# Transformer block: layer norm, 16-head attention, FP8-style quantised feed-forward, residual

A Trainium2 kernel in raw Bass, and a series of changes to it. Each change is traced through the code, then its result is given.

The kernel normalises 4096 rows, projects q and k in 512-column chunks, splits them into three bf16 parts kept in DRAM, and then loops over 16 heads. For each head, `scores` on `pe` fills two PSUM banks per group (three groups rotate), `exps` on `act` turns each group into probabilities in a ring of 12 `probs` slots, and `weighted_sum` on `pe` accumulates values and row sums. The first pass shifts the scores by a maximum sampled over `AK` keys plus headroom. If a sum overflows, a flag makes every engine run the pass `second` with true maxima. Counting semaphores such as `st_done`, `exp_done`, `pv_done`, `misc_full` and `misc_free` order the engines, with start values such as `EXP_0` added so that early waits pass.

## The inputs

The reference program's inputs, by name, type and shape:

~~~text
L0_attn_query: float32 [1, 4096, 256]
L0_attn_mask: int32 [2, 512]
L0_attn_q_w: float32 [256, 256]
L0_attn_q_b: float32 [256]
L0_attn_k_w: float32 [256, 256]
L0_attn_k_b: float32 [256]
L0_attn_v_w: float32 [256, 256]
L0_attn_v_b: float32 [256]
L0_attn_out_w: float32 [256, 256]
L0_attn_out_b: float32 [256]
L0_ffn_weight: float32 [256, 256]
L0_ffn_bias: float32 [256]
~~~

## The kernel

This version passes the check below. Parts that the changes do not touch are left out, as marked.

~~~python
from contextlib import ExitStack
import concourse.bass as bass
from concourse import mybir
ALU = mybir.AluOpType
ACT = mybir.ActivationFunctionType
AX = mybir.AxisListType
F32 = mybir.dt.float32
BF16 = mybir.dt.bfloat16
I32 = mybir.dt.int32
P = 128
HEADS = 16
EPS = 1e-5
FP8_MAX = 448.0
FP8_MIN_NORMAL = 2.0 ** -6
ROUND_TO_3_BITS = 1.5 * 2.0 ** 20
EXPONENT_BITS = 0x7F800000
PARTS = 3
TERMS = 6
OVERFLOW_MARGIN = 2.0 ** 10
HEADROOM = 16.0
LEAD = 3
WIDE = 2
BUFS = 3
RING = 12
VCOLS = 32
def program(nc, x, wq, bq, wk, bk, wv, bv, wo, bo, wf, bf, out):
    _, S, D = x.shape
    DH = D // HEADS
    KD = D // P
    NT = S // P
    CHUNK = 512
    CT = CHUNK // P
    NCH = S // CHUNK
    QB = 4
    UQ = QB * CHUNK
    UNITS = S // UQ
    KT = S // P
    STEPS = UNITS * KT
    UT = UQ // P
    KROWS = TERMS * DH
    STACK = KROWS + PARTS
    UT4 = QB * KT
    UE = -(-UT4 // WIDE)
    HT, HE = UNITS * UT4, UNITS * UE
    AK = 64
    SCALE = float(DH) ** -0.5
    NH1 = HEADS + 1
    assert (KD, UNITS, DH, TERMS * DH, RING % WIDE) == (2, 2, 16, 96, 0)
    q_dram = nc.dram_tensor("q_parts", [PARTS, NH1 * DH, S], BF16, kind="Internal").ap()
    k_dram = nc.dram_tensor("k_parts", [PARTS, NH1 * DH, S], BF16, kind="Internal").ap()
    xnT_dram = nc.dram_tensor("xnT_copy", [P, KD, S], F32, kind="Internal").ap()
    with ExitStack() as ctx:
        def sb(name, shape, dt=F32):
            return ctx.enter_context(nc.sbuf_tensor(name, shape, dt))
        def sem(name):
            return ctx.enter_context(nc.semaphore(name))
# ... lines 57 to 62 left out
        bv_sb = sb("bv_sb", [P, 2, D])
        bo_sb = sb("bo_sb", [P, 2, D])
        bf_sb = sb("bf_sb", [P, 2, D])
        ident = sb("ident", [P, P])
        ident_bf = sb("ident_bf", [P, P], BF16)
        ones = sb("ones", [P, 1])
        zeros = sb("zeros", [P, 1])
        table_pad = sb("table_pad", [P, 1])
        stats = sb("stats", [P, 8, 6])
        ln = sb("ln", [P, 6, 8])
        amax = sb("amax", [P, 2, 8])
        amax_all = sb("amax_all", [P, 2])
        fscale = sb("fscale", [P, 2, 4])
        out_scale = sb("out_scale", [P, 1])
        parts = [sb(f"parts{i}", [P, PARTS, CHUNK], BF16) for i in range(4)]
        q_st = sb("q_st", [STACK, S], BF16)
        k_st = sb("k_st", [STACK, S], BF16)
        v_st = sb("v_st", [P, KT, VCOLS])
        probs = sb("probs", [P, RING * CHUNK])
        xnc = [probs[:, i * CT * D:(i + 1) * CT * D].rearrange("p (t d) -> p t d", t=CT) for i in range(2)]
        xnTc = [probs[:, (2 + i) * CT * D:(3 + i) * CT * D].rearrange("p (k c) -> p k c", k=KD) for i in range(2)]
        xnT_again = [probs[:, i * CT * D:(i + 1) * CT * D].rearrange("p (k c) -> p k c", k=KD) for i in range(4)]
        mcol = sb("mcol", [P, UT])
        mpart = sb("mpart", [P, S // CHUNK])
        neg = sb("neg", [P, P // UT, UT], BF16)
        neg_full = sb("neg_full", [P, UT])
        neg_rest = sb("neg_rest", [P, UT])
        neg_row = sb("neg_row", [PARTS * UT, P], BF16)
        o_sb = sb("o_sb", [P, CHUNK])
        o_junk = sb("o_junk", [P, CHUNK])
        o_inf = sb("o_inf", [P, UNITS * HEADS])
        rden = sb("rden", [P, UT])
        all_ok = sb("all_ok", [P, 2])
        flag = sb("flag", [1, 1], I32)
        rest = [o_sb, o_junk]
        xq = w_sb["f"][:, :, :].rearrange("p k n -> p (k n)")
        qt = [sb("qt0", [P, CHUNK]), sb("qt1", [P, CHUNK]), o_junk]
# ... lines 100 to 106 left out
        banks = ctx.enter_context(nc.psum_tensor("banks", [P, 8, CHUNK], F32))
# ... lines 108 to 148 left out
        class Pass:
            def __init__(self, tag, full):
                self.full = full
                self.q_in = [sem(f"{tag}_q_in{i}") for i in range(2)]
# ... lines 153 to 169 left out
        SAVES = 32 * 4 + 16 * 4
# ... lines 171 to 174 left out
        FIRST_MAX = {4: (0,), 5: (1,), 6: (2, 3)}
        def term(o, par):
            return 2 + 2 * par + o, parts[2 * par + o]
        def saved_before(cc, second_half):
            if second_half:
                return cc * 16 + (SAVED_0 + 32 * 4)
            return cc * 32 + SAVED_0
        def exp_of(tile):
            u, r = divmod(tile, UT4)
            return u * UE + r // WIDE, r % WIDE, min(WIDE, UT4 - r // WIDE * WIDE)
        def banks_user(e):
            return BUFS if e >= BUFS else e + HE - ((HE - 1 - e) // BUFS * BUFS + e)
        def ring_user(tile):
            u, r = divmod(tile, UT4)
            r -= RING
            if r < 0:
                u, r = u - 1, r + RING
                r += (UT4 - 1 - r) // RING * RING
            return u * KT + r // QB
# ... lines 194 to 198 left out
        def _(sp):
            wn = {"q": wq, "k": wk, "v": wv, "o": wo, "f": wf}
            def load_w(n):
                sp.dma_start(w_sb[n][:, :, :], wn[n].rearrange("(k p) n -> p k n", p=P)).then_inc(w_in[n], 16)
            def load_x(t0, t1, s):
                sp.dma_start(x_all[:, t0:t1, :], x_v[:, t0:t1, :]).then_inc(s, 16)
# ... lines 205 to 229 left out
            for c in (first, second):
                sp.sem_inc(c.exp_done, EXP_0)
                sp.sem_inc(c.pv_done, PV_0)
                sp.sem_inc(c.acc_free, ACC_0)
            def save_parts(n, cc, par, half):
                cols = bass.ds(n * CHUNK, CHUNK)
                for o in range(2):
                    dram = (q_dram, k_dram)[o]
                    if o or half:
                        sp.wait_ge(lo_done, n * 2 + (LO_0 + o + 1 + half * 2 * NCH))
                    buf = parts[2 * par + o]
                    sp.dma_start(dram[:, half * P:(half + 1) * P, cols].rearrange("a r c -> r a c"),
                                 buf[:, :, :]).then_inc(parts_saved[2 * par + o], 16)
                    if half == 0:
                        sp.dma_start(dram[:, HEADS * DH:NH1 * DH, cols].rearrange("a r c -> r a c"),
                                     buf[0:DH, :, :]).then_inc(parts_saved[2 * par + o], 16)
            with sp.Fori(0, NCH // 2) as cc:
                for par in range(2):
                    n = cc * 2 + par
                    sp.wait_ge(lo_done, n * 2 + (LO_0 + 1))
                    sp.dma_start(xnT_dram[:, :, bass.ds(n * CHUNK, CHUNK)], xnTc[par][:, :, :]
                                 ).then_inc(xT_saved[par], 16)
                    save_parts(n, cc, par, 0)
            def load_xT(n):
                sp.dma_start(xnT_again[n % 4][:, :, :], xnT_dram[:, :, n * CHUNK:(n + 1) * CHUNK]
                             ).then_inc(xT_back[n % 4], 16)
            for n in range(4):
                sp.wait_ge(xT_saved[n % 2], SAVED_0 + 16 * (NCH // 2))
                if n < 2:
                    sp.wait_ge(turned, 2 * (NCH - 1 + n))
                else:
                    sp.wait_ge(v_mm, 2 * (NCH - 1 + n - 2))
                load_xT(n)
            for i in range(4):
                sp.wait_ge(parts_saved[i], SAVED_0 + 32 * 4)
            def load_q(c, head, u):
                rows, cols = bass.ds(head * DH, DH), slice(u * UQ, (u + 1) * UQ)
                at = 0
                for a in (3, 2, 1):
                    for i in range(a):
                        sp.dma_start(q_st[at:at + DH, cols], q_dram[i, rows, cols]).then_inc(c.q_in[u], 16)
                        at += DH
            def load_k(c, head, half):
                rows, cols = bass.ds(head * DH, DH), slice(half * (S // 2), (half + 1) * (S // 2))
                for at, i in enumerate((0, 0, 0, 1, 1, 2)):
                    sp.dma_start(k_st[at * DH:(at + 1) * DH, cols], k_dram[i, rows, cols]).then_inc(c.k_in[half], 16)
            def load_rows(c, u, count):
                sp.wait_ge(c.row_ready, count)
                for i in range(PARTS):
                    sp.dma_start(q_st[KROWS + i:KROWS + i + 1, u * UQ:(u + 1) * UQ]
                                 .rearrange("o (t c) -> o t c", c=P),
                                 neg_row[i * UT:(i + 1) * UT, :]).then_inc(c.row_in[u], 16)
            def load_first_head(c):
                for u in range(2):
                    load_k(c, 0, u)
                    load_q(c, 0, u)
            load_first_head(first)
            for n in range(NCH):
                if n + 4 < NCH:
                    sp.wait_ge(qk_done, 2 * (NCH + n + 1))
                    load_xT(n + 4)
                if n == NCH - 1:
                    load_rows(first, 0, 1)
                save_parts(n, n // 2, n % 2, 1)
            for i in range(4):
                sp.wait_ge(parts_saved[i], SAVED_0 + SAVES)
            def attend(c):
                if c.full:
                    load_first_head(c)
                    load_rows(c, 0, 1)
                with sp.Fori(0, HEADS) as h:
                    nxt = sp.snap(h + 1)
                    if not c.full:
                        sp.wait_ge(xq_used, h + 1)
                        half_cols = xnT_dram.rearrange("p k s -> p (k s)")
                        sp.dma_start(xq, half_cols[:, bass.ds(h * CHUNK, CHUNK)]).then_inc(xq_in, 16)
                    load_rows(c, 1, h * 2 + 2)
                    sp.wait_ge(c.st_done, h * HE + UE)
                    load_q(c, nxt, 0)
                    sp.wait_ge(c.st_done, h * HE + (exp_of(UT4 + UT4 // 2 - 1)[0] + 1))
                    load_k(c, nxt, 0)
                    if not c.full:
                        load_rows(c, 0, h * 2 + 3)
                    sp.wait_ge(c.st_done, h * HE + HE)
                    load_k(c, nxt, 1)
                    load_q(c, nxt, 1)
                    if c.full:
                        load_rows(c, 0, h * 2 + 3)
                for u in range(2):
                    sp.wait_ge(c.q_in[u], 16 * TERMS * NH1)
                    sp.wait_ge(c.k_in[u], 16 * TERMS * NH1)
# ... lines 321 to 334 left out
        def _(pool):
            count = [0]
            def constant(ins):
                count[0] += 1
                ins.then_inc(consts, 1)
                pool.wait_ge(consts, count[0])
            constant(pool.memset(ident[:, :], 0.0))
            constant(pool.affine_select(out=ident[:, :], in_=ident[:, :], compare_op=ALU.not_equal, fill=1.0, base=0,
                                        pattern=[[-1, P]], channel_multiplier=1))
            constant(pool.tensor_copy(ident_bf[:, :], ident[:, :]))
            constant(pool.memset(v_st[:, :, :], 0.0))
            constant(pool.memset(v_st[:, :, DH:DH + 1], 1.0))
            constant(pool.memset(k_st[KROWS:STACK, :], 1.0))
            constant(pool.memset(ones[:, :], 1.0))
            constant(pool.memset(zeros[:, :], 0.0))
            constant(pool.memset(neg[:, :, :], 0.0))
            def stage_chunk(n, par):
                pool.tensor_copy(xnc[par][:, :, :], xn_all[:, bass.ds(n * CT, CT), :]).then_inc(xnc_ready, 1)
            def low(n, par):
                for o in range(2):
                    pool.wait_ge(mid_done, n * 2 + (o + 1))
                    buf = term(o, par)[1]
                    pool.tensor_tensor(buf[:, 2, :], rest[o][:, :], buf[:, 1, :], ALU.subtract).then_inc(lo_done, 1)
            pool.wait_ge(xn_ready, 1)
            for par in range(2):
                stage_chunk(par, par)
            with pool.Fori(0, NCH // 2 - 1) as cc:
                for par in range(2):
                    n = cc * 2 + par
                    pool.wait_ge(turned, n * 2 + 2)
                    pool.wait_ge(xn_ready, cc + 2)
                    stage_chunk(n + 2, par)
                    low(n, par)
            for par in range(2):
                low(NCH - 2 + par, par)
            RMAX = bass.bass_isa.ReduceOp.max
            pool.wait_ge(amax_ready, 1)
            pool.partition_all_reduce(amax_all[:, :], amax[:, :, 7], P, RMAX).then_inc(amax_shared, 1)
            with pool.Fori(0, NCH // 2) as cc:
                for par in range(2):
                    low(cc * 2 + (NCH + par), par)
            pool.wait_ge(v_done, V_0 + 2 * NCH)
            def attend(c):
                with pool.Fori(0, HEADS) as h:
                    for half in range(2):
                        pool.wait_ge(c.pv_done, h * STEPS + (PV_0 - STEPS) + KT + (half + 1) * (KT // 2))
                        rows = slice(half * (KT // 2), (half + 1) * (KT // 2))
                        pool.tensor_copy(v_st[:, rows, 0:DH], v_all[:, rows, bass.ds(h * DH, DH)]
                                         ).then_inc(c.v_in[half], 1)
            attend(first)
            pool.wait_ge(flag_ready, 1)
            ok = pool.value_load(flag[0:1, 0:1], min_val=0, max_val=P)
            with pool.If(ok < P):
                attend(second)
                pool.wait_ge(pass2_end, 3)
            with pool.Fori(0, NT // 4) as g:
                pool.wait_ge(c_turned, g + 1)
                pool.tensor_copy(cx[:, :, :], ctx_all[:, bass.ds(g * 4, 4), :]).then_inc(cx_ready, 1)
        @block.scalar
        def _(act):
            def root(g):
                act.wait_ge(var_ready, g + 1)
                act.activation(ln[:, 1, :], ln[:, 0, :], ACT.Sqrt).then_inc(root_ready, 1)
            def copy_turned(n, par, save_count):
                for k in range(KD):
                    act.wait_ge(turned, n * 2 + (k + 1))
                    if k == 0:
                        act.wait_ge(xT_saved[par], save_count)
                    act.activation(xnTc[par][:, k, :], banks[:, k, :], ACT.Copy).then_inc(xT_ready, 1)
            def high(n, cc, par, o, half):
                bank, buf = term(o, par)
                act.wait_ge(parts_saved[2 * par + o], saved_before(cc, half))
                act.wait_ge(qk_done, n * 2 + (o + 1))
                act.activation(buf[:, 0, :], banks[:, bank, :], ACT.Identity,
                               bias=qk_bias[:, o, half:half + 1]).then_inc(hi_done, 1)
            def middle(n, par, o):
                act.wait_ge(rest_done, n * 2 + (REST_0 + o + 1))
                act.activation(term(o, par)[1][:, 1, :], rest[o][:, :], ACT.Copy).then_inc(mid_done, 1)
            root(0)
            copy_turned(0, 0, SAVED_0)
            act.wait_ge(bias_in, 16 * 8)
            def group(cc, last):
                if not last:
                    root(cc + 1)
                for par in range(2):
                    n = cc * 2 + par
                    high(n, cc, par, 0, 0)
                    high(n, cc, par, 1, 0)
                    if not (last and par):
                        copy_turned(n + 1, 1 - par, cc * 16 + (SAVED_0 + 16 * par))
                    middle(n, par, 0)
                    middle(n, par, 1)
# ... lines 427 to 436 left out
            def attend(c):
                def exps(h, e):
                    tile = e // UE * UT4 + e % UE * WIDE
                    wide = exp_of(tile)[2]
                    at = tile % UT4 % RING * CHUNK
                    act.wait_ge(c.st_done, h * HE + (e + 1))
                    used = max(ring_user(i) for i in range(tile, tile + wide))
                    act.wait_ge(c.pv_done, h * STEPS + (PV_0 + used + 1))
                    bank = WIDE * (e % BUFS)
                    act.activation(probs[:, at:at + wide * CHUNK].rearrange("p (t c) -> p t c", t=wide),
                                   banks[:, bank:bank + wide, :], ACT.Exp, scale=SCALE).then_inc(c.exp_done, 1)
                act.wait_ge(consts, 9)
                act.activation(table_pad[:, :], ones[:, :], ACT.Exp)
                with act.Fori(0, HEADS) as h:
                    for e in range(HE):
                        exps(h, e)
                for e in range(LEAD + 1):
                    exps(HEADS, e)
            attend(first)
            act.wait_ge(flag_ready, 1)
            ok = act.value_load(flag[0:1, 0:1], min_val=0, max_val=P)
            with act.If(ok < P):
                attend(second)
                act.wait_ge(second.exp_done, EXP_0 + HEADS * HE + LEAD + 1)
                act.sem_inc(pass2_end, 1)
                act.wait_ge(pass2_end, 3)
            with act.Fori(0, NT // 4) as g:
                for b in range(2):
                    act.wait_ge(c_turned, g + 2)
                    act.activation(ctxT[:, b, :], banks[:, b, :], ACT.Copy).then_inc(cT_ready, 1)
        @block.vector
        def _(dve):
            links = [0]
            def link(ins):
                links[0] += 1
                ins.then_inc(ln_chain, 1)
                dve.wait_ge(ln_chain, links[0])
            def make_scale(i):
                g, r, s, inv = (fscale[:, i, j:j + 1] for j in range(4))
                link(dve.tensor_scalar(g, amax_all[:, i:i + 1], 1e-12, None, ALU.max))
                link(dve.reciprocal(r, g))
                link(dve.tensor_scalar(s, r, FP8_MAX, FP8_MAX, ALU.mult, ALU.min))
                link(dve.reciprocal(inv, s))
            def quantise(dst, src, s, step):
                y, c, r = (t[:, :] for t in qt)
                step(dve.tensor_scalar(y, src, s, None, ALU.mult))
                step(dve.tensor_scalar(c.bitcast(I32), y.bitcast(I32), EXPONENT_BITS, None, ALU.bitwise_and))
                step(dve.tensor_scalar(c, c, FP8_MIN_NORMAL, ROUND_TO_3_BITS, ALU.max, ALU.mult))
                step(dve.tensor_tensor(r, y, c, ALU.add))
                step(dve.tensor_tensor(y, r, c, ALU.subtract))
                return dve.tensor_scalar(dst, y, FP8_MAX, -FP8_MAX, ALU.min, ALU.max)
            LN_LINKS = 9
            def normalise_rows(g):
                done = [0]
                def step(ins):
                    done[0] += 1
                    ins.then_inc(ln_chain, 1)
                    dve.wait_ge(ln_chain, g * LN_LINKS + done[0])
# ... lines 495 to 504 left out
                dve.scalar_tensor_tensor(out=ln[:, 0, :], in0=ln[:, 4, :], scalar=0.25, in1=ln[:, 3, :],
                                         op0=ALU.mult, op1=ALU.add).then_inc(var_ready, 1)
                dve.wait_ge(root_ready, g + 1)
                step(dve.reciprocal(ln[:, 2, :], ln[:, 1, :]))
# ... lines 509 to 521 left out
            def remainders(n, par, half, outputs=(0, 1)):
                for o in outputs:
                    bank, buf = term(o, par)
                    dve.wait_ge(lo_done, n * 2 + (LO_0 - 2 + o + 1))
                    dve.wait_ge(hi_done, n * 2 + (o + 1))
                    dve.scalar_tensor_tensor(out=rest[o][:, :], in0=banks[:, bank, :],
                                             scalar=qk_bias[:, o, half:half + 1], in1=buf[:, 0, :],
                                             op0=ALU.add, op1=ALU.subtract).then_inc(rest_done, 1)
            def values(n):
                for b in range(2):
                    dve.wait_ge(v_mm, n * 2 + (b + 1))
                    dve.tensor_tensor(v_all[:, bass.ds(n * CT + 2 * b, 2), :],
                                      banks[:, 6 + b, :].rearrange("p (t d) -> p t d", t=2), bv_sb[:, :, :],
                                      ALU.add).then_inc(v_done, 1)
            dve.wait_ge(x_in[0], 16 * 4)
            normalise_rows(0)
# ... lines 538 to 552 left out
            def quantise_weight():
                dve.wait_ge(lo_done, LO_0 + 4 * NCH)
                quantise(w8T[:, :, :].rearrange("p k n -> p (k n)"), wf_flat, fscale[:, 1, 2:3], link
                         ).then_inc(xq_used, 1)
                dve.wait_ge(xq_used, 1)
            QUANT_STEPS = 6
            qn = [0]
            def attend(c):
                MAX_LINKS = 4 + c.full * UT
                SUM_LINKS = 1 if c.full else 2
                HEAD_LINKS = 2 * (MAX_LINKS + SUM_LINKS)
                def chain(ins, count):
                    ins.then_inc(c.chain, 1)
                    dve.wait_ge(c.chain, count)
                def maxima(job0, link0):
                    if c.full:
                        with dve.Fori(0, UT) as i:
                            for kb in range(S // CHUNK):
                                dve.wait_ge(c.misc_full, i * (S // CHUNK) + (job0 + kb + 1))
                                dve.tensor_reduce(mpart[:, kb:kb + 1], misc, AX.X, ALU.max).then_inc(c.misc_free, 1)
                            dve.wait_ge(c.misc_free, i * (S // CHUNK) + (job0 + S // CHUNK))
                            chain(dve.tensor_reduce(mcol[:, bass.ds(i, 1)], mpart[:, :], AX.X, ALU.max),
                                  i + (link0 + 1))
                        link0 = link0 + UT
                    else:
                        for j in range(c.max_jobs):
                            some_maxima(j, job0)
                        dve.wait_ge(c.misc_free, job0 + c.max_jobs)
                    minus_maxima(job0 + c.max_jobs, link0)
                def some_maxima(j, job0):
                    dve.wait_ge(c.misc_full, job0 + (j + 1))
                    dve.tensor_reduce(mcol[:, 4 * j:4 * j + 4], misc[:, 0:4 * AK].rearrange("p (t k) -> p t k", t=4),
                                      AX.X, ALU.max).then_inc(c.misc_free, 1)
                def minus_maxima(job, link0):
                    negate(link0)
                    to_rows(job)
                def negate(link0):
                    above = 0.0 if c.full else HEADROOM / SCALE
                    chain(dve.tensor_scalar(neg_full[:, :], mcol[:, :], -1.0, -above, ALU.mult, ALU.add), link0 + 1)
                    chain(dve.tensor_copy(neg[:, 0, :], neg_full[:, :]), link0 + 2)
                    chain(dve.tensor_tensor(neg_rest[:, :], neg_full[:, :], neg[:, 0, :], ALU.subtract), link0 + 3)
                    chain(dve.tensor_copy(neg[:, 1, :], neg_rest[:, :]), link0 + 4)
                    dve.tensor_tensor(neg[:, 2, :], neg_rest[:, :], neg[:, 1, :], ALU.subtract).then_inc(c.neg_ready, 1)
                def to_rows(job):
                    dve.wait_ge(c.misc_full, job + 1)
                    dve.tensor_copy(neg_row[:, :], misc.bitcast(BF16)[0:PARTS * UT, 0:P]
                                    ).then_inc(c.row_ready, 1)
                    dve.wait_ge(c.row_ready, neg_count[0])
                    dve.sem_inc(c.misc_free, 1)
                neg_count = [1]
                def take_sums(h, u, link0):
                    dve.wait_ge(c.pv_done, h * STEPS + (PV_0 + (u + 1) * KT))
                    dve.tensor_copy(o_sb[:, :], acc).then_inc(c.acc_free, 1)
                    dve.wait_ge(c.acc_free, h * 2 + (u + 1 + ACC_0))
                    if not c.full:
                        chain(dve.scalar_tensor_tensor(out=o_junk[:, :], in0=o_sb[:, :], scalar=OVERFLOW_MARGIN,
                                                       in1=zeros[:, :].to_broadcast([P, CHUNK]), op0=ALU.mult,
                                                       op1=ALU.mult, accum_out=o_inf[:, bass.ds(h * 2 + u, 1)]),
                              link0 + 1)
                def normalise(h, u, job, link0):
                    sums = misc.rearrange("p (c j d) -> p c j d", c=4, j=QB)
                    dve.wait_ge(c.misc_full, job + 1)
                    chain(dve.reciprocal(rden[:, :].rearrange("p (c j) -> p c j", c=4), sums[:, :, :, DH]), link0 + 1)
                    for cc in range(4):
                        dst = ctx_all[:, u * UT:(u + 1) * UT, bass.ds(h * DH, DH)]
                        last = dve.tensor_tensor(
                            dst.rearrange("p (j c) d -> p c j d", c=4)[:, cc], sums[:, cc, :, 0:DH],
                            rden[:, QB * cc:QB * (cc + 1)].unsqueeze(2).to_broadcast([P, QB, DH]), ALU.mult)
                    last.then_inc(c.misc_free, 1)
                if not c.full:
# ... lines 623 to 649 left out
                        def qstep(ins):
                            qn[0] += 1
                            ins.then_inc(quant_chain, 1)
                            dve.wait_ge(quant_chain, h * QUANT_STEPS + qn[0])
# ... lines 654 to 663 left out
            link(dve.tensor_reduce(all_ok[:, 0:1], o_inf[:, :], AX.X, ALU.add))
            dve.tensor_scalar(all_ok[:, 1:2], all_ok[:, 0:1], 0.0, None, ALU.is_equal).then_inc(flag_ok, 1)
            dve.wait_ge(flag_sum, 1)
            dve.tensor_copy(flag[0:1, 0:1], misc[0:1, 0:1]).then_inc(flag_ready, 1)
            dve.wait_ge(flag_ready, 1)
            ok = dve.value_load(flag[0:1, 0:1], min_val=0, max_val=P)
            with dve.If(ok < P):
                attend(second)
                dve.wait_ge(second.misc_free, HEADS * second.head_jobs + second.max_jobs + 1)
                dve.sem_inc(pass2_end, 1)
                dve.wait_ge(pass2_end, 3)
            with dve.Fori(0, NT // 4) as g:
                for b in range(2):
                    dve.wait_ge(out_ready, g * 2 + (b + 1))
                    dve.wait_ge(ffn_done, g * 2 + (b + 1))
                    dve.scalar_tensor_tensor(out=y_sb[b], in0=banks[:, 4 + b, :], scalar=out_scale[:, 0:1],
                                             in1=bf_sb[:, :, :].rearrange("p t d -> p (t d)"), op0=ALU.mult,
                                             op1=ALU.add).then_inc(y_done, 1)
                for b in range(2):
                    dve.wait_ge(proj_done, g * 2 + (b + 1))
                    dve.tensor_tensor(res[b][:, :].rearrange("p (t d) -> p t d", t=2),
                                      banks[:, 2 + b, :].rearrange("p (t d) -> p t d", t=2),
                                      x_all[:, bass.ds(g * 4 + 2 * b, 2), :], ALU.add).then_inc(res_done, 1)
                    dve.wait_ge(res_done, g * 2 + (b + 1 + 2))
                    dve.wait_ge(y_done, g * 2 + (2 + 2))
                    dve.wait_ge(out_saved[b], g * 16 + OUT_0)
                    dve.tensor_tensor(o_out[b][:, :], res[b][:, :], y_sb[b], ALU.add).then_inc(out_ready, 1)
        @block.tensor
        def _(pe):
            pe.wait_ge(consts, 9)
            for n in "qkv":
                pe.wait_ge(w_in[n], 16)
            def turn(n, par):
                pe.wait_ge(xnc_ready, n + 1)
                for k in range(KD):
                    for j in range(CT):
                        last = pe.transpose(banks[:, k, j * P:(j + 1) * P], xnc[par][:, j, k * P:(k + 1) * P],
                                            ident[:, :])
                    last.then_inc(turned, 1)
            def project(n, par, half, xT, outputs=(0, 1)):
                for o in outputs:
                    pe.wait_ge(rest_done, n * 2 + (REST_0 - 4 + o + 1))
                    for k in range(KD):
                        last = pe.matmul(banks[:, term(o, par)[0], :],
                                         w_sb["qk"[o]][:, k, half * P:(half + 1) * P],
                                         xT[:, k, :], start=(k == 0), stop=(k == KD - 1))
                    last.then_inc(qk_done, 1)
            def project_v(n, par):
                for b in range(2):
                    pe.wait_ge(v_done, n * 2 + (V_0 - 2 + b + 1))
                    for j in range(2):
                        for k in range(KD):
                            t = 2 * b + j
                            last = pe.matmul(banks[:, 6 + b, j * D:(j + 1) * D],
                                             xnTc[par][:, k, t * P:(t + 1) * P], w_sb["v"][:, k, :],
                                             start=(k == 0), stop=(k == KD - 1))
                    last.then_inc(v_mm, 1)
            def group(cc, last):
                for par in range(2):
                    n = cc * 2 + par
                    pe.wait_ge(xT_ready, n * 2 + 2)
                    project(n, par, 0, xnTc[par])
                    if not (last and par):
                        turn(n + 1, 1 - par)
                    project_v(n, par)
# ... lines 729 to 732 left out
            def attend(c):
                def misc_job(job, ready):
                    if ready:
                        pe.wait_ge(c.misc_free, job)
                def max_job(u, j, job, ready=True):
                    misc_job(job, ready)
                    for i in range(4):
                        at = u * UQ + (4 * j + i) * P
                        last = pe.matmul(misc[:, i * AK:(i + 1) * AK], q_st[0:KROWS, at:at + P], k_st[0:KROWS, 0:AK],
                                         start=True, stop=True)
                    last.then_inc(c.misc_full, 1)
                def all_max_jobs(u, job0, loads):
                    with pe.Fori(0, UT) as i:
                        for s in (c.q_in[u], *c.k_in):
                            pe.wait_ge(s, loads)
                        for kb in range(S // CHUNK):
                            pe.wait_ge(c.misc_free, i * (S // CHUNK) + (job0 + kb))
                            pe.matmul(misc, q_st[0:KROWS, bass.ds(i * P + u * UQ, P)],
                                      k_st[0:KROWS, kb * CHUNK:(kb + 1) * CHUNK], start=True, stop=True
                                      ).then_inc(c.misc_full, 1)
                def turn_maxima(job, count):
                    misc_job(job, True)
                    pe.wait_ge(c.neg_ready, count)
                    pe.transpose(misc.bitcast(BF16)[:, 0:P], neg[:, :, :].rearrange("p a t -> p (a t)"),
                                 ident_bf[:, :]).then_inc(c.misc_full, 1)
                def turn_sums(h, u, job):
                    misc_job(job, True)
                    pe.wait_ge(c.acc_free, h * 2 + (u + 1 + ACC_0))
                    for i in range(4):
                        last = pe.transpose(misc[:, i * P:(i + 1) * P], o_sb[:, i * P:(i + 1) * P], ident[:, :])
                    last.then_inc(c.misc_full, 1)
                def scores(h, e, before_unit=None):
                    nxt, e = divmod(e, HE)
                    u, r0 = e // UE, e % UE * WIDE
                    if r0 == 0:
                        if before_unit:
                            before_unit(u, nxt)
                        pe.wait_ge(c.row_in[u], h * 48 + 48 * (1 + nxt))
                        pe.wait_ge(c.q_in[u], h * (16 * TERMS) + 16 * TERMS * (1 + nxt))
                    pe.wait_ge(c.exp_done, h * HE + (EXP_0 + nxt * HE + e - banks_user(e) + 1))
                    for r in range(r0, min(r0 + WIDE, UT4)):
                        kt, qb = divmod(r, QB)
                        if u == 0 and r % (UT4 // 2) == 0:
                            pe.wait_ge(c.k_in[r // (UT4 // 2)], h * (16 * TERMS) + 16 * TERMS * (1 + nxt))
                        last = pe.matmul(banks[:, WIDE * (e % BUFS) + r - r0, :], k_st[:, kt * P:(kt + 1) * P],
                                         q_st[:, u * UQ + qb * CHUNK:u * UQ + (qb + 1) * CHUNK],
                                         start=True, stop=True)
                    last.then_inc(c.st_done, 1)
                def weighted_sum(h, t):
                    u, kt = divmod(t, KT)
                    if kt == 0:
                        pe.wait_ge(c.acc_free, h * 2 + (u + ACC_0))
                    if u == 0 and kt % (KT // 2) == 0:
                        pe.wait_ge(c.v_in[kt // (KT // 2)], h + 1)
                    pe.wait_ge(c.exp_done, h * HE + (EXP_0 + exp_of(QB * t + QB - 1)[0] + 1))
                    for qb in range(QB):
                        at = (QB * kt + qb) % RING * CHUNK
                        last = pe.matmul(banks[VCOLS * qb:VCOLS * (qb + 1), 6, :], v_st[:, kt, :],
                                         probs[:, at:at + CHUNK],
                                         start=(kt == 0), stop=(kt == KT - 1), tile_position=(0, VCOLS * qb))
                    last.then_inc(c.pv_done, 1)
# ... lines 794 to 805 left out
                else:
                    for n in range(NCH):
                        pe.wait_ge(xT_back[n % 4], 16 * (n // 4 + 1))
                        if n < NCH - 1:
                            project(NCH + n, n % 2, 1, xnT_again[n % 4])
                        else:
                            project(NCH + n, n % 2, 1, xnT_again[n % 4], (0,))
                            turn_maxima(c.max_jobs, 1)
                            project(NCH + n, n % 2, 1, xnT_again[n % 4], (1,))
                        for j in FIRST_MAX.get(n, ()):
                            if j == 0:
                                pe.wait_ge(c.q_in[0], 16 * TERMS)
                                pe.wait_ge(c.k_in[0], 16 * TERMS)
                                pe.wait_ge(v_done, V_0 + 2 * NCH)
                            max_job(0, j, j, ready=j > 0)
                    pe.wait_ge(rest_done, REST_0 + 4 * NCH)
                JOB0 = c.max_jobs + 1
                for e in range(LEAD + 1):
                    scores(0, e)
                with pe.Fori(0, HEADS) as h:
                    job = h * c.head_jobs + JOB0
                    def at(t):
                        return exp_of(QB * t)[0]
                    jobs = {at(KT + 1): lambda: turn_sums(h, 0, job + (c.max_jobs + 1))}
                    if not c.full:
                        for j in range(c.max_jobs):
                            jobs[at(14 + 2 * j)] = lambda j=j: max_job(1, j, job + j)
                            jobs[at(51 + j)] = lambda j=j: max_job(0, j, job + (c.max_jobs + 2 + j))
                        jobs[at(22)] = lambda: turn_maxima(job + c.max_jobs, h * 2 + 2)
                        jobs[at(57)] = lambda: turn_maxima(job + (2 * c.max_jobs + 2), h * 2 + 3)
                    def maximum_first(u, nxt):
                        j0 = job if u else job + (c.max_jobs + 2)
                        all_max_jobs(u, j0, h * (16 * TERMS) + 16 * TERMS * (1 + nxt))
                        turn_maxima(j0 + c.max_jobs, h * 2 + (2 if u else 3))
                    for e in range(HE):
                        if e:
                            scores(h, e + LEAD, maximum_first if c.full else None)
                        if not c.full and e in (at(14), at(51)):
                            pe.wait_ge(c.q_in[e < UE], h * (16 * TERMS) + 16 * TERMS * (1 + (e >= UE)))
                            pe.wait_ge(c.k_in[0], h * (16 * TERMS) + 16 * TERMS * (1 + (e >= UE)))
                        if e in jobs:
                            jobs[e]()
                        for t in range(STEPS):
                            if exp_of(QB * t + QB - 1)[0] == e:
                                weighted_sum(h, t)
                    scores(h, HE + LEAD)
                    turn_sums(h, 1, job + (2 * c.max_jobs + 3))
                pe.wait_ge(c.exp_done, EXP_0 + HEADS * HE + LEAD + 1)
            attend(first)
            pe.wait_ge(first.misc_free, HEADS * first.head_jobs + first.max_jobs + 1)
            pe.wait_ge(flag_ok, 1)
            pe.matmul(misc[0:1, 0:1], all_ok[:, 1:2], ones[:, :], start=True, stop=True).then_inc(flag_sum, 1)
            pe.wait_ge(flag_ready, 1)
            ok = pe.value_load(flag[0:1, 0:1], min_val=0, max_val=P)
            with pe.If(ok < P):
                attend(second)
                pe.wait_ge(second.misc_free, HEADS * second.head_jobs + second.max_jobs + 1)
                pe.sem_inc(pass2_end, 1)
                pe.wait_ge(pass2_end, 3)
# ... lines 865 to 890 left out
_INS = ["L0_attn_query", "L0_attn_q_w", "L0_attn_q_b", "L0_attn_k_w", "L0_attn_k_b", "L0_attn_v_w", "L0_attn_v_b",
        "L0_attn_out_w", "L0_attn_out_b", "L0_ffn_weight", "L0_ffn_bias"]
def kernel(**inputs):
# ... lines 894 to 899 left out
    for name in _INS:
# ... lines 901 to 905 left out
        args.append(nc.dram_tensor(f"in_{name}_dram", a.shape, _mybir.dt.from_np(a.dtype), kind="ExternalInput").ap())
    shape = inputs["L0_attn_query"].shape
    args.append(nc.dram_tensor("out_0_dram", shape, _mybir.dt.float32, kind="ExternalOutput").ap())
# ... lines 909 to 912 left out
~~~

## The check

Each version is built for the chip and then run in the instruction-level simulator with its race detector on. The run must end, and the outputs must be finite and agree with the reference within bounds. A version can fail by a data race (a PSUM bank conflict among them), a semaphore race, a deadlock, NaN or inf, wrong values, a read of memory that it has not written, or a refusal by the build. The simulator fills memory that was never written with NaN and refuses most reads of bytes that still belong to an earlier tile.

## Change 1, to the kernel above

~~~diff
--- before.py
+++ after.py
@@ -19,6 +19,7 @@
 OVERFLOW_MARGIN = 2.0 ** 10
 HEADROOM = 16.0
 LEAD = 3
+EARLY = 2
 WIDE = 2
 BUFS = 3
 RING = 12
@@ -450,14 +451,14 @@
                 with act.Fori(0, HEADS) as h:
                     for e in range(HE):
                         exps(h, e)
-                for e in range(LEAD + 1):
+                for e in range(LEAD + EARLY):
                     exps(HEADS, e)
             attend(first)
             act.wait_ge(flag_ready, 1)
             ok = act.value_load(flag[0:1, 0:1], min_val=0, max_val=P)
             with act.If(ok < P):
                 attend(second)
-                act.wait_ge(second.exp_done, EXP_0 + HEADS * HE + LEAD + 1)
+                act.wait_ge(second.exp_done, EXP_0 + HEADS * HE + LEAD + EARLY)
                 act.sem_inc(pass2_end, 1)
                 act.wait_ge(pass2_end, 3)
             with act.Fori(0, NT // 4) as g:
@@ -820,7 +821,7 @@
                             max_job(0, j, j, ready=j > 0)
                     pe.wait_ge(rest_done, REST_0 + 4 * NCH)
                 JOB0 = c.max_jobs + 1
-                for e in range(LEAD + 1):
+                for e in range(LEAD + EARLY):
                     scores(0, e)
                 with pe.Fori(0, HEADS) as h:
                     job = h * c.head_jobs + JOB0
@@ -838,7 +839,7 @@
                         all_max_jobs(u, j0, h * (16 * TERMS) + 16 * TERMS * (1 + nxt))
                         turn_maxima(j0 + c.max_jobs, h * 2 + (2 if u else 3))
                     for e in range(HE):
-                        if e:
+                        if e >= EARLY:
                             scores(h, e + LEAD, maximum_first if c.full else None)
                         if not c.full and e in (at(14), at(51)):
                             pe.wait_ge(c.q_in[e < UE], h * (16 * TERMS) + 16 * TERMS * (1 + (e >= UE)))
~~~

The change adds `EARLY = 2`, has `pe` issue `LEAD + EARLY` score groups before the head loop and start in-loop `scores` at `e >= EARLY`, and lengthens the scalar engine's tail and final wait. Two things are to be checked: whether each head's `scores` calls raise `st_done` by exactly `HE`, as `exps` counts, and whether `exp_done` waits on both engines agree with the groups issued.

Before the head loop `scores(0, e)` issues groups 0 to 4. With `HE` = 128, the loop body issues groups 5 to 130 for `e` = 2 to 127, and the unchanged `scores(h, HE + LEAD)` adds group 131. That is 127 groups per head, while `exps` counts 128. Group 132, which is group 4 of the next head, is issued nowhere. `st_done` stands at 132 after head 0 and at 259 after head 1.

For group 0 of a next head `banks_user(0)` is 2, so `scores` waits for `exp_done` at `EXP_0` + h * 128 + 127. At `h` = 0 that needs 127 activations with 128 groups issued; at `h` = 1 it needs 255 with 132 + 123 = 255 issued. At `h` = 2 it needs 383, and only 259 + 123 = 382 groups are issued.

The 383rd activation is `exps(2, 126)`, which waits for `st_done` at 2 * 128 + 127 = 383. Only the group that `pe` is holding back could raise `st_done` to 383. `pe` waits for `act` and `act` for `pe`, so neither moves again.

Verdict: it deadlocks.

Result: the version deadlocked.

~~~text
DeadlockException: Deadlock detected!
simulate(): machine quiescent with 6 timeline(s) still parked — deadlock:
  Core 0: PE waits for ACT, ACT waits for PE.
  The program has branches, so an instruction said to be still to come may never run.
  Core 0: PE is stuck at I-4844 (EventSemaphore, just before kernel.py:778): a_exp_done (Sem161) is 638 and must be >= 639. ACT I-906 (Activation, kernel.py:447) adds 1 on each pass of its loop, and ACT is stuck in that loop at I-1660; 132 more instructions would add to it.
  Core 0: ACT is stuck at I-1660 (RegisterAlu, just before kernel.py:447): a_st_done (Sem160) is 382 and must be >= 383. PE I-3822 (Matmult, kernel.py:778) adds 1 on each pass of its loop, and PE is stuck in that loop at I-4844; 126 more instructions would add to it.
[cut]
~~~

## Change 2, to the kernel above

~~~diff
--- before.py
+++ after.py
@@ -16,8 +16,6 @@
 EXPONENT_BITS = 0x7F800000
 PARTS = 3
 TERMS = 6
-OVERFLOW_MARGIN = 2.0 ** 10
-HEADROOM = 16.0
 LEAD = 3
 WIDE = 2
 BUFS = 3
@@ -66,7 +64,6 @@
         ident = sb("ident", [P, P])
         ident_bf = sb("ident_bf", [P, P], BF16)
         ones = sb("ones", [P, 1])
-        zeros = sb("zeros", [P, 1])
         table_pad = sb("table_pad", [P, 1])
         stats = sb("stats", [P, 8, 6])
         ln = sb("ln", [P, 6, 8])
@@ -85,7 +82,6 @@
         mcol = sb("mcol", [P, UT])
         mpart = sb("mpart", [P, S // CHUNK])
         neg = sb("neg", [P, P // UT, UT], BF16)
-        neg_full = sb("neg_full", [P, UT])
         neg_rest = sb("neg_rest", [P, UT])
         neg_row = sb("neg_row", [PARTS * UT, P], BF16)
         o_sb = sb("o_sb", [P, CHUNK])
@@ -346,7 +342,6 @@
             constant(pool.memset(v_st[:, :, DH:DH + 1], 1.0))
             constant(pool.memset(k_st[KROWS:STACK, :], 1.0))
             constant(pool.memset(ones[:, :], 1.0))
-            constant(pool.memset(zeros[:, :], 0.0))
             constant(pool.memset(neg[:, :, :], 0.0))
             def stage_chunk(n, par):
                 pool.tensor_copy(xnc[par][:, :, :], xn_all[:, bass.ds(n * CT, CT), :]).then_inc(xnc_ready, 1)
@@ -445,7 +440,7 @@
                     bank = WIDE * (e % BUFS)
                     act.activation(probs[:, at:at + wide * CHUNK].rearrange("p (t c) -> p t c", t=wide),
                                    banks[:, bank:bank + wide, :], ACT.Exp, scale=SCALE).then_inc(c.exp_done, 1)
-                act.wait_ge(consts, 9)
+                act.wait_ge(consts, 8)
                 act.activation(table_pad[:, :], ones[:, :], ACT.Exp)
                 with act.Fori(0, HEADS) as h:
                     for e in range(HE):
@@ -558,7 +553,7 @@
             QUANT_STEPS = 6
             qn = [0]
             def attend(c):
-                MAX_LINKS = 4 + c.full * UT
+                MAX_LINKS = 3 + c.full * UT
                 SUM_LINKS = 1 if c.full else 2
                 HEAD_LINKS = 2 * (MAX_LINKS + SUM_LINKS)
                 def chain(ins, count):
@@ -587,11 +582,10 @@
                     negate(link0)
                     to_rows(job)
                 def negate(link0):
-                    above = 0.0 if c.full else HEADROOM / SCALE
-                    chain(dve.tensor_scalar(neg_full[:, :], mcol[:, :], -1.0, -above, ALU.mult, ALU.add), link0 + 1)
-                    chain(dve.tensor_copy(neg[:, 0, :], neg_full[:, :]), link0 + 2)
-                    chain(dve.tensor_tensor(neg_rest[:, :], neg_full[:, :], neg[:, 0, :], ALU.subtract), link0 + 3)
-                    chain(dve.tensor_copy(neg[:, 1, :], neg_rest[:, :]), link0 + 4)
+                    chain(dve.tensor_scalar(neg[:, 0, :], mcol[:, :], -1.0, None, ALU.mult), link0 + 1)
+                    chain(dve.scalar_tensor_tensor(out=neg_rest[:, :], in0=mcol[:, :], scalar=-1.0, in1=neg[:, 0, :],
+                                                   op0=ALU.mult, op1=ALU.subtract), link0 + 2)
+                    chain(dve.tensor_copy(neg[:, 1, :], neg_rest[:, :]), link0 + 3)
                     dve.tensor_tensor(neg[:, 2, :], neg_rest[:, :], neg[:, 1, :], ALU.subtract).then_inc(c.neg_ready, 1)
                 def to_rows(job):
                     dve.wait_ge(c.misc_full, job + 1)
@@ -605,10 +599,8 @@
                     dve.tensor_copy(o_sb[:, :], acc).then_inc(c.acc_free, 1)
                     dve.wait_ge(c.acc_free, h * 2 + (u + 1 + ACC_0))
                     if not c.full:
-                        chain(dve.scalar_tensor_tensor(out=o_junk[:, :], in0=o_sb[:, :], scalar=OVERFLOW_MARGIN,
-                                                       in1=zeros[:, :].to_broadcast([P, CHUNK]), op0=ALU.mult,
-                                                       op1=ALU.mult, accum_out=o_inf[:, bass.ds(h * 2 + u, 1)]),
-                              link0 + 1)
+                        chain(dve.tensor_scalar(o_junk[:, :], o_sb[:, :], 0.0, None, ALU.mult, ALU.add,
+                                                accum_out=o_inf[:, bass.ds(h * 2 + u, 1)]), link0 + 1)
                 def normalise(h, u, job, link0):
                     sums = misc.rearrange("p (c j d) -> p c j d", c=4, j=QB)
                     dve.wait_ge(c.misc_full, job + 1)
@@ -690,7 +682,7 @@
                     dve.tensor_tensor(o_out[b][:, :], res[b][:, :], y_sb[b], ALU.add).then_inc(out_ready, 1)
         @block.tensor
         def _(pe):
-            pe.wait_ge(consts, 9)
+            pe.wait_ge(consts, 8)
             for n in "qkv":
                 pe.wait_ge(w_in[n], 16)
             def turn(n, par):
~~~

The change drops the headroom, the overflow margin, `zeros` and `neg_full`, shortens `negate` by one link, and tests sums by multiplying `o_sb` by zero. Two things are to be checked: whether the `c.chain` counts in `negate` and `take_sums` stay consecutive under the new `MAX_LINKS`, and whether `o_inf` still exposes every sum that must trigger `second` now that scores are shifted by the bare sampled maximum.

`negate` now makes three `chain` calls, at `link0 + 1` to `link0 + 3`, and `MAX_LINKS` is `3 + c.full * UT`; the `UT` further links belong to the `Fori` in `maxima`. `take_sums` keeps one call at `link0 + 1`, so `SUM_LINKS` stands and `HEAD_LINKS` follows from both. The second step reads `mcol` and `neg[:, 0, :]` after the first link is awaited, and the three bf16 parts now add up to minus `mcol`. `constant` runs eight times, and both printed waits on `consts` outside `constant` ask for 8.

`mcol` is the maximum over 64 keys that are also among the 4096 summed, so one exponent is about zero and the sum cannot vanish. A much larger unsampled score makes an exponential infinite. Column `DH` of `v_st` holds 1.0, so that row sum in `o_sb` is infinite too. Infinity times 0.0 is NaN; `accum_out` carries it into `o_inf`, the reduction keeps it, `ALU.is_equal` against 0.0 fails, and `ok < P` starts `second`. Finite entries add zero, and `normalise` cancels the shift between numerator and sum. The dropped margin also caught finite sums within a factor of 2 ** 10 of the fp32 limit; these now stay in the first pass, where only a sum above 2 ** 126 has a subnormal reciprocal.

Verdict: it passes the check.

Result: the version passed the check.

## Change 3, on top of change 2

~~~diff
--- before.py
+++ after.py
@@ -40,7 +40,7 @@
     UT4 = QB * KT
     UE = -(-UT4 // WIDE)
     HT, HE = UNITS * UT4, UNITS * UE
-    AK = 64
+    AK = 128
     SCALE = float(DH) ** -0.5
     NH1 = HEADS + 1
     assert (KD, UNITS, DH, TERMS * DH, RING % WIDE) == (2, 2, 16, 96, 0)
@@ -64,7 +64,6 @@
         ident = sb("ident", [P, P])
         ident_bf = sb("ident_bf", [P, P], BF16)
         ones = sb("ones", [P, 1])
-        table_pad = sb("table_pad", [P, 1])
         stats = sb("stats", [P, 8, 6])
         ln = sb("ln", [P, 6, 8])
         amax = sb("amax", [P, 2, 8])
@@ -440,19 +439,17 @@
                     bank = WIDE * (e % BUFS)
                     act.activation(probs[:, at:at + wide * CHUNK].rearrange("p (t c) -> p t c", t=wide),
                                    banks[:, bank:bank + wide, :], ACT.Exp, scale=SCALE).then_inc(c.exp_done, 1)
-                act.wait_ge(consts, 8)
-                act.activation(table_pad[:, :], ones[:, :], ACT.Exp)
                 with act.Fori(0, HEADS) as h:
                     for e in range(HE):
                         exps(h, e)
-                for e in range(LEAD + 1):
+                for e in range(LEAD):
                     exps(HEADS, e)
             attend(first)
             act.wait_ge(flag_ready, 1)
             ok = act.value_load(flag[0:1, 0:1], min_val=0, max_val=P)
             with act.If(ok < P):
                 attend(second)
-                act.wait_ge(second.exp_done, EXP_0 + HEADS * HE + LEAD + 1)
+                act.wait_ge(second.exp_done, EXP_0 + HEADS * HE + LEAD)
                 act.sem_inc(pass2_end, 1)
                 act.wait_ge(pass2_end, 3)
             with act.Fori(0, NT // 4) as g:
@@ -812,7 +809,7 @@
                             max_job(0, j, j, ready=j > 0)
                     pe.wait_ge(rest_done, REST_0 + 4 * NCH)
                 JOB0 = c.max_jobs + 1
-                for e in range(LEAD + 1):
+                for e in range(LEAD):
                     scores(0, e)
                 with pe.Fori(0, HEADS) as h:
                     job = h * c.head_jobs + JOB0
@@ -830,8 +827,7 @@
                         all_max_jobs(u, j0, h * (16 * TERMS) + 16 * TERMS * (1 + nxt))
                         turn_maxima(j0 + c.max_jobs, h * 2 + (2 if u else 3))
                     for e in range(HE):
-                        if e:
-                            scores(h, e + LEAD, maximum_first if c.full else None)
+                        scores(h, e + LEAD, maximum_first if c.full else None)
                         if not c.full and e in (at(14), at(51)):
                             pe.wait_ge(c.q_in[e < UE], h * (16 * TERMS) + 16 * TERMS * (1 + (e >= UE)))
                             pe.wait_ge(c.k_in[0], h * (16 * TERMS) + 16 * TERMS * (1 + (e >= UE)))
@@ -840,9 +836,8 @@
                         for t in range(STEPS):
                             if exp_of(QB * t + QB - 1)[0] == e:
                                 weighted_sum(h, t)
-                    scores(h, HE + LEAD)
                     turn_sums(h, 1, job + (2 * c.max_jobs + 3))
-                pe.wait_ge(c.exp_done, EXP_0 + HEADS * HE + LEAD + 1)
+                pe.wait_ge(c.exp_done, EXP_0 + HEADS * HE + LEAD)
             attend(first)
             pe.wait_ge(first.misc_free, HEADS * first.head_jobs + first.max_jobs + 1)
             pe.wait_ge(flag_ok, 1)
~~~

The change sets `AK` to 128, removes `table_pad` with its wait and activation, and runs `scores` `LEAD` groups ahead instead of `LEAD + 1`. Two things are to be checked: whether `st_done` and `exp_done` totals agree between `scores`, `exps` and the final waits at the new lead, and whether the four `AK`-wide products of `max_job` fit `misc` and match what `some_maxima` reads.

Three groups precede the head loop, and each head issues `scores(h, e + LEAD)` for `e` = 0 to 127, which is groups 3 to 130: 128 per head, 16 * 128 + 3 in all. `exps` runs 16 * 128 times plus `LEAD`, and both final waits name that total. Group `e + 3` needs `e + 1` activations of its head while groups up to `e + 2` are issued. At the wrap, group 128 needs 127 activations and group 129 needs 128, all of issued groups. The `probs` slots of the last two are released by step 60, issued at `e` = 121. Every wait can be met. The removed activation was the only printed `act` line reading `ones`.

`all_max_jobs` writes a `CHUNK`-wide product into `misc`, so it has 512 columns. `max_job` writes four products of 128 columns, exactly filling it, and `some_maxima` reads `0:4 * AK` as four runs of 128. The Trainium skill's page "PSUM — Partial Sum Buffer" states that a group's first matmul clears status bits, not data, so the earlier quarters survive.

Verdict: it passes the check.

Result: the version passed the check.

## Change 4, to the kernel above

~~~diff
--- before.py
+++ after.py
@@ -19,6 +19,7 @@
 OVERFLOW_MARGIN = 2.0 ** 10
 HEADROOM = 16.0
 LEAD = 3
+EARLY = 2
 WIDE = 2
 BUFS = 3
 RING = 12
@@ -450,14 +451,14 @@
                 with act.Fori(0, HEADS) as h:
                     for e in range(HE):
                         exps(h, e)
-                for e in range(LEAD + 1):
+                for e in range(LEAD + EARLY):
                     exps(HEADS, e)
             attend(first)
             act.wait_ge(flag_ready, 1)
             ok = act.value_load(flag[0:1, 0:1], min_val=0, max_val=P)
             with act.If(ok < P):
                 attend(second)
-                act.wait_ge(second.exp_done, EXP_0 + HEADS * HE + LEAD + 1)
+                act.wait_ge(second.exp_done, EXP_0 + HEADS * HE + LEAD + EARLY)
                 act.sem_inc(pass2_end, 1)
                 act.wait_ge(pass2_end, 3)
             with act.Fori(0, NT // 4) as g:
@@ -820,7 +821,7 @@
                             max_job(0, j, j, ready=j > 0)
                     pe.wait_ge(rest_done, REST_0 + 4 * NCH)
                 JOB0 = c.max_jobs + 1
-                for e in range(LEAD + 1):
+                for e in range(LEAD + EARLY):
                     scores(0, e)
                 with pe.Fori(0, HEADS) as h:
                     job = h * c.head_jobs + JOB0
@@ -838,7 +839,7 @@
                         all_max_jobs(u, j0, h * (16 * TERMS) + 16 * TERMS * (1 + nxt))
                         turn_maxima(j0 + c.max_jobs, h * 2 + (2 if u else 3))
                     for e in range(HE):
-                        if e:
+                        if e >= EARLY:
                             scores(h, e + LEAD, maximum_first if c.full else None)
                         if not c.full and e in (at(14), at(51)):
                             pe.wait_ge(c.q_in[e < UE], h * (16 * TERMS) + 16 * TERMS * (1 + (e >= UE)))
@@ -848,9 +849,10 @@
                         for t in range(STEPS):
                             if exp_of(QB * t + QB - 1)[0] == e:
                                 weighted_sum(h, t)
-                    scores(h, HE + LEAD)
+                    for e in range(EARLY):
+                        scores(h, HE + LEAD + e)
                     turn_sums(h, 1, job + (2 * c.max_jobs + 3))
-                pe.wait_ge(c.exp_done, EXP_0 + HEADS * HE + LEAD + 1)
+                pe.wait_ge(c.exp_done, EXP_0 + HEADS * HE + LEAD + EARLY)
             attend(first)
             pe.wait_ge(first.misc_free, HEADS * first.head_jobs + first.max_jobs + 1)
             pe.wait_ge(flag_ok, 1)
~~~

The change adds `EARLY = 2`, so that `LEAD + EARLY` score groups precede the head loop and `EARLY` groups close each head, with the scalar engine's tail and final waits adjusted. Two things are to be checked: whether every head's `scores` calls cover `HE` consecutive groups in the order `exps` consumes them, and whether each `exp_done` wait in the closing groups can be met before `turn_sums`.

Groups 0 to 4 precede the head loop. In a head, `e` = 2 to 127 issues groups 5 to 130, and the closing loop issues 131 and 132, which are groups 3 and 4 of the next head. The next head resumes with group 5, so each head adds 128 consecutive groups and none is skipped or repeated. The total, 16 * 128 + 5, equals the activations of `exps` and both final waits. At `e` = 1 `weighted_sum(h, 0)` needs two activations of groups already issued.

Group 131 has index 3 and waits for the next head's first activation; group 132 waits for its second. Those activations need `st_done` for groups 128 and 129, issued at `e` = 125 and 126. They write `probs` slots 0 to 3, for which `ring_user` yields -2: step 62 of the current head, issued at `e` = 125. Nothing here needs `acc_free`, `misc_free` or `turn_sums`, so `pe` passes both waits and reaches `turn_sums`. Before the first head, groups 3 and 4 likewise wait only for activations of groups 0 and 1.

Verdict: it passes the check.

Result: the version passed the check.

## Change 5, on top of change 3

~~~diff
--- before.py
+++ after.py
@@ -245,16 +245,12 @@
                     sp.dma_start(xnT_dram[:, :, bass.ds(n * CHUNK, CHUNK)], xnTc[par][:, :, :]
                                  ).then_inc(xT_saved[par], 16)
                     save_parts(n, cc, par, 0)
-            def load_xT(n):
-                sp.dma_start(xnT_again[n % 4][:, :, :], xnT_dram[:, :, n * CHUNK:(n + 1) * CHUNK]
-                             ).then_inc(xT_back[n % 4], 16)
-            for n in range(4):
-                sp.wait_ge(xT_saved[n % 2], SAVED_0 + 16 * (NCH // 2))
-                if n < 2:
-                    sp.wait_ge(turned, 2 * (NCH - 1 + n))
-                else:
-                    sp.wait_ge(v_mm, 2 * (NCH - 1 + n - 2))
-                load_xT(n)
+            def load_xT(n, par):
+                sp.dma_start(xnTc[par][:, :, :], xnT_dram[:, :, n * CHUNK:(n + 1) * CHUNK]).then_inc(xT_back[par], 16)
+            for i in range(2):
+                sp.wait_ge(xT_saved[i], SAVED_0 + 16 * (NCH // 2))
+                sp.wait_ge(v_mm, 2 * (NCH - 1 + i))
+                load_xT(i, i)
             for i in range(4):
                 sp.wait_ge(parts_saved[i], SAVED_0 + 32 * 4)
             def load_q(c, head, u):
@@ -280,18 +276,17 @@
                     load_q(c, 0, u)
             load_first_head(first)
             for n in range(NCH):
-                if n + 4 < NCH:
+                par = n % 2
+                save_parts(n, n // 2, par, 1)
+                if n + 2 < NCH:
                     sp.wait_ge(qk_done, 2 * (NCH + n + 1))
-                    load_xT(n + 4)
-                if n == NCH - 1:
-                    load_rows(first, 0, 1)
-                save_parts(n, n // 2, n % 2, 1)
+                    load_xT(n + 2, par)
             for i in range(4):
                 sp.wait_ge(parts_saved[i], SAVED_0 + SAVES)
             def attend(c):
                 if c.full:
                     load_first_head(c)
-                    load_rows(c, 0, 1)
+                load_rows(c, 0, 1)
                 with sp.Fori(0, HEADS) as h:
                     nxt = sp.snap(h + 1)
                     if not c.full:
@@ -355,6 +350,7 @@
             with pool.Fori(0, NCH // 2 - 1) as cc:
                 for par in range(2):
                     n = cc * 2 + par
+                    low(n, par)
                     pool.wait_ge(turned, n * 2 + 2)
                     pool.wait_ge(xn_ready, cc + 2)
                     stage_chunk(n + 2, par)
@@ -573,7 +569,7 @@
                     minus_maxima(job0 + c.max_jobs, link0)
                 def some_maxima(j, job0):
                     dve.wait_ge(c.misc_full, job0 + (j + 1))
-                    dve.tensor_reduce(mcol[:, 4 * j:4 * j + 4], misc[:, 0:4 * AK].rearrange("p (t k) -> p t k", t=4),
+                    dve.tensor_reduce(mcol[:, 4 * j:4 * j + 4], misc.rearrange("p (t k) -> p t k", t=4),
                                       AX.X, ALU.max).then_inc(c.misc_free, 1)
                 def minus_maxima(job, link0):
                     negate(link0)
@@ -727,7 +723,7 @@
                     misc_job(job, ready)
                     for i in range(4):
                         at = u * UQ + (4 * j + i) * P
-                        last = pe.matmul(misc[:, i * AK:(i + 1) * AK], q_st[0:KROWS, at:at + P], k_st[0:KROWS, 0:AK],
+                        last = pe.matmul(misc[:, i * P:(i + 1) * P], q_st[0:KROWS, at:at + P], k_st[0:KROWS, 0:AK],
                                          start=True, stop=True)
                     last.then_inc(c.misc_full, 1)
                 def all_max_jobs(u, job0, loads):
~~~

The change reloads transposed chunks into `xnTc` through two `xT_back` semaphores, moves `load_rows` into `attend`, adds a `low` call in the pool loop, and spaces `max_job` outputs by `P`. Two things are to be checked: whether `pe` waits on and projects from the semaphores and buffers `load_xT` now fills, and whether `low` raises `lo_done` exactly twice per chunk, as its waiters count.

`load_xT` now fills `xnTc[par]` and raises only `xT_back[0]` and `xT_back[1]`. `pe` still waits on `xT_back[n % 4]` and projects from `xnT_again[n % 4]`. Chunk 0 would come from the region of `xnc[0]`, and chunk 2 would wait on `xT_back[2]`, which no load raises. That fault lies in `attend(first)`, after the first round of chunks.

The pool loop already ends with `low(n, par)` after `stage_chunk`, so the added line runs it twice and raises `lo_done` four times per chunk where `remainders` counts two. For chunk 0 both calls write `parts[0][:, 2, :]`. Between them pool waits on `mid_done`, which needs `lo_done` no higher than `LO_0`, and on `turned` and `xn_ready`, which the version it starts from awaits before its only `low`. None of these waits covers the first write. The Trainium skill's page "GPSIMD Engine Reference" states that consecutive Pool instructions are no barrier. One core owns the same partitions in both writes, but the first count also lets `dve` overwrite `rest[0]` under the second read. The unordered write is met in the first pass.

Verdict: it fails with a data race.

Result: the version failed with a data race.

~~~text
RaceCondition: Single-core race (core 0)
WRITE(parts0) without proper synchronization with prior op WRITE(parts0) which is Pool instruction #17, but this WRITE is only synchronized with Pool instructions through #15.
Prior Instruction I-527 :  PL TensorTensor wait:S[mid_done]>=R[Pool_tmp_524] out=[dt.bfloat16@parts0_set+1024:[[1536, 128], [1, 512]]] in=[dt.float32@o_sb_set:[[512, 128], [1, 512]], dt.bfloat16@parts0_set+512:[[1536, 128], [1, 512]]] op=AluOpType.subtract  update:S[lo_done]++1
Current Instruction I-548 :  PL TensorTensor wait:S[mid_done]>=R[Pool_tmp_524] out=[dt.bfloat16@parts0_set+1024:[[1536, 128], [1, 512]]] in=[dt.float32@o_sb_set:[[512, 128], [1, 512]], dt.bfloat16@parts0_set+512:[[1536, 128], [1, 512]]] op=AluOpType.subtract  update:S[lo_done]++1
~~~
